# A change to a kernel

A Trainium2 kernel in raw Bass. Each change is traced through the code before it is run; then its result is given, and at the end why.

## The inputs

The reference program's inputs, by name, type and shape:

~~~text
L0_attn_a_hidden_states: float32 [8, 1024, 256]
L0_attn_a_mu_x: float32 [256]
L0_attn_a_W_x1: float32 [160, 256]
L0_attn_a_W_x2: float32 [256, 160]
L0_attn_a_x_bias: float32 [5, 256]
L0_attn_a_W_r: float32 [128, 256]
L0_attn_a_W_k: float32 [128, 256]
L0_attn_a_W_v: float32 [256, 256]
L0_attn_a_W_g: float32 [256, 256]
L0_attn_a_A_w: float32 [64, 256]
L0_attn_a_B_w: float32 [128, 64]
L0_attn_a_b_w: float32 [128]
L0_attn_a_bonus: float32 [4, 32]
L0_attn_a_gn_weight: float32 [256]
L0_attn_a_gn_bias: float32 [256]
L0_attn_a_W_o: float32 [256, 256]
L0_attn_b_Wqkv: float32 [256, 768]
L0_attn_b_bqkv: float32 [768]
L0_attn_b_Wout: float32 [256, 256]
L0_attn_b_bout: float32 [256]
L0_ffn_fast_b: float32 [16, 16]
L0_ffn_w_fc: float32 [1024, 256]
L0_ffn_w_proj: float32 [256, 1024]
L0_ffn_u: float32 [1024, 16]
L0_ffn_v: float32 [16, 256]
L0_ffn_gate: float32 []
~~~

## The kernel

This version passes the check below. Parts that the changes do not touch are left out, as marked.

~~~python
import math
from contextlib import ExitStack
import numpy as np
from concourse import mybir
F32 = mybir.dt.float32
F32R = mybir.dt.float32r
ALU = mybir.AluOpType
ACT = mybir.ActivationFunctionType
AX = mybir.AxisListType
P = 128
BATCH, SEQ, DIM = 8, 1024, 256
KT = DIM // P
TOKENS = BATCH * SEQ
TILES = TOKENS // P
BANK = 512
CHUNK = BANK
CT = CHUNK // P
CHUNKS = TOKENS // CHUNK
EPS = 1e-5
HEADS_A, KD, VD, LOWRANK, GATERANK, MIXES = 4, 128, 256, 32, 64, 5
HK, HV = KD // HEADS_A, VD // HEADS_A
SUB = 32
DIAG = 6
TREE = 7
HIDDEN, RANK = 1024, 16
HT = HIDDEN // P
HEADS, HD, GROUP = 16, 16, 4
GROUPS = HEADS // GROUP
QB = SEQ // P
HALVES = SEQ // BANK
MAIN = 3 * HD
BIASROWS = 4 * QB
SHIFTROW = 96
STACK = SHIFTROW + 2
def round12(a):
    m, e = np.frexp(np.asarray(a, np.float64))
    return np.ldexp(np.rint(m * 4096) / 4096, e).astype(np.float32)
def hi_lo(a):
    hi = round12(a)
    return hi, round12(a - hi)
def slopes():
    start = 2 ** (-2 ** (-(math.log2(HEADS) - 3)))
    return np.asarray([start ** i for i in range(HEADS)], dtype=np.float32)
SLOPE_LO = [h for h in range(HEADS) if hi_lo(slopes()[h])[1] != 0]
def constants():
    c = {"c_ident": np.eye(P, dtype=np.float32)}
    s, t = np.arange(P)[:, None] % SUB, np.arange(SUB)[None, :]
    parts = [s == t]
    for level in range(DIAG - 1):
        m = 1 << level
        parts.append((s // (2 * m) == t // (2 * m)) & (s // m % 2 == 0) & (t // m % 2 == 1))
    c["c_mask"] = np.stack(parts, 1).astype(np.float32).reshape(P, DIAG * SUB)
    q = np.arange(SEQ)
    picked = (q[None, :] // P == np.arange(QB)[:, None]).astype(np.float32)
    c["c_qbias"] = np.concatenate([picked * (q % P)] * 2 + [picked] * 2).astype(np.float32)
    i, j = np.arange(QB)[:, None], q[None, :] // P
    sign = np.sign(i - j)
    near = np.arange(P)
    kbias, diag = [], []
    for h, slope in enumerate(slopes().astype(np.float64)):
        a, b = hi_lo(-slope * sign), hi_lo(slope * (sign * (q % P) - P * np.abs(i - j)))
        kbias.append(np.concatenate([a[0], a[1], b[0], b[1]]))
        d = hi_lo(-slope * np.abs(near[:, None] - near[None, :]))
        diag += [d[0]] + [d[1]] * (h in SLOPE_LO)
    c["c_kbias"] = np.stack(kbias)
    c["c_diag"] = np.stack(diag, 1)
    return {k: np.ascontiguousarray(v) for k, v in c.items()}
class Queue:
    def __init__(self, sem):
        self.sem, self.items, self.count, self.reached = sem, [], 0, {}
    def do(self, issue):
        self.items.append([issue, None, 0])
    def wait(self, *tokens):
        for sem, value in tokens:
            if self.reached.get(sem.name, 0) < value:
                self.reached[sem.name] = value
                self.items.append([None, sem, value])
    def mark(self):
        last = self.items[-1]
        if last[1] is None:
            self.count += 1
            last[1], last[2] = self.sem, 1
            self.marked = (self.sem, self.count)
        return self.marked
    def emit(self, engine):
        for issue, sem, value in self.items:
            if issue is None:
                engine.wait_ge(sem, value)
            elif sem is None:
                issue(engine)
            else:
                issue(engine).then_inc(sem, value)
        self.items = []
class Lane:
    def __init__(self, sem):
        self.sem, self.count = sem, 0
    def start(self, queue, out, in_):
        self.count += 16
        queue.items.append([lambda e: e.dma_start(out, in_), self.sem, 16])
        return (self.sem, self.count)
class Slot:
    def __init__(self, buf):
        self.buf, self.read = buf, ()
class Ring:
    def __init__(self, bufs):
        self.slots, self.n = [Slot(b) for b in bufs], 0
    def take(self):
        self.n += 1
        return self.slots[(self.n - 1) % len(self.slots)]
def matmul(pe, out, lhsT, rhs, start=True, stop=True, tile=None):
    if tile is None:
        pe.do(lambda e: e.matmul(out, lhsT, rhs, start=start, stop=stop))
    else:
        pe.do(lambda e: e.matmul(out, lhsT, rhs, start=start, stop=stop, tile_position=tile))
def transpose(pe, out, in_, ident):
    pe.do(lambda e: e.transpose(out, in_, ident))
def activation(act, out, in_, func, bias=0.0, scale=1.0):
    act.do(lambda e: e.activation(out, in_, func, bias=bias, scale=scale))
def copy(q, out, in_):
    q.do(lambda e: e.tensor_copy(out, in_))
def act_copy(act, out, in_):
    act.do(lambda e: e.activation(out, in_, ACT.Copy))
def tensor2(q, out, a, b, op):
    q.do(lambda e: e.tensor_tensor(out, a, b, op))
def scalar2(q, out, in_, s1, s2, op0, op1):
    q.do(lambda e: e.tensor_scalar(out, in_, s1, s2, op0, op1))
def scalar1(q, out, in_, s1, op0):
    q.do(lambda e: e.tensor_scalar(out, in_, s1, None, op0))
def fused(dve, out, in0, scalar, in1, op0, op1):
    dve.do(lambda e: e.scalar_tensor_tensor(out=out, in0=in0, scalar=scalar, in1=in1, op0=op0, op1=op1))
def reduce(dve, out, in_, op, negate=False, absolute=False):
    dve.do(lambda e: e.tensor_reduce(out, in_, axis=AX.X, op=op, negate=negate, apply_absolute_value=absolute))
def memset(q, out, value):
    q.do(lambda e: e.memset(out, value))
def spread(ap, n):
    return ap.unsqueeze(len(ap.shape)).to_broadcast(list(ap.shape) + [n])
def token_tiles(dram):
    return dram.rearrange("b (t p) c -> p (b t) c", p=P)
def words(ap):
    return ap.bitcast(F32)
class Pipeline:
    def __init__(self):
        self.steps = {}
    def together(self, *stages):
        running = [[s[0], s[1], 0, s[2] if len(s) > 2 else 1.0] for s in stages if s is not None]
        while running:
            stage = min(running, key=lambda r: (r[2] + 0.5) / (self.steps.get(r[0], 16) * r[3]))
            if next(stage[1], running) is running:
                self.steps[stage[0]] = max(stage[2], 1)
                running.remove(stage)
            stage[2] += 1
class Core:
    def __init__(self, nc, ctx):
        self.nc = nc
        sem = lambda n: ctx.enter_context(nc.semaphore(n))
        self.pe, self.act, self.dve = Queue(sem("pe_done")), Queue(sem("act_done")), Queue(sem("dve_done"))
        self.pool, self.sp = Queue(sem("pool_done")), Queue(sem("sp_done"))
        self.banks = ctx.enter_context(nc.psum_tensor("banks", [P, 8, BANK], F32))
    def run(self):
        with self.nc.Block() as block:
            block.sync(self.sp.emit)
            block.tensor(self.pe.emit)
            block.scalar(self.act.emit)
            block.vector(self.dve.emit)
            block.gpsimd(self.pool.emit)
class Normalizer:
    def __init__(self, core, sb, name, tiles):
        self.core, self.tiles = core, tiles
        self.stats = sb(f"{name}_stats", [P, tiles, 6])
        self.mean_var = sb(f"{name}_mean_var", [P, tiles, 2])
        self.rstd = sb(f"{name}_rstd", [P, tiles])
        self.minus_half = sb(f"{name}_minus_half", [P, tiles])
        memset(core.pool, self.minus_half[:, :], -0.5)
        self.ready = core.pool.mark()
        self.applied = ()
    def statistics(self, x, arrived):
        dve, pool = self.core.dve, self.core.pool
        dve.wait(*arrived, *self.applied)
        for i in range(self.tiles):
            dve.do(lambda e, i=i: e.bn_stats(self.stats[:, i, :], x[:, i, :]))
        dve.wait(dve.mark())
        for i in range(self.tiles):
            dve.do(lambda e, i=i: e.bn_aggr(self.mean_var[:, i, :], self.stats[:, i, :]))
        pool.wait(self.ready, dve.mark())
        scalar1(pool, self.rstd[:, :], self.mean_var[:, :, 1], EPS, ALU.add)
        pool.wait(pool.mark())
        tensor2(pool, self.rstd[:, :], self.rstd[:, :], self.minus_half[:, :], ALU.pow)
        return pool.mark()
    def scale(self, out, x, i):
        scalar2(self.core.dve, out, x[:, i, :], self.mean_var[:, i, 0:1], self.rstd[:, i:i + 1],
                ALU.subtract, ALU.mult)
def recurrent_mixer(core, x_in, x_out, d):
    nc, pe, act, dve, pool, sp, banks = core.nc, core.pe, core.act, core.dve, core.pool, core.sp, core.banks
    with ExitStack() as ctx:
        sb = lambda n, s, dt=F32: ctx.enter_context(nc.sbuf_tensor("a_" + n, s, dt))
        lane = lambda n: Lane(ctx.enter_context(nc.semaphore("a_" + n)))
        C2 = 2 * SUB
        X_BUFS = 5
        ident, mask = sb("ident", [P, P]), sb("mask", [P, DIAG * SUB])
# ... lines 200 to 207 left out
        xs = [sb(f"x{i}", [P, CT, DIM]) for i in range(X_BUFS)]
# ... lines 209 to 225 left out
        diag = sb("diag", [P, HEADS_A, SUB])
        pair = Ring([sb(f"pair{i}", [P, HEADS_A, P]) for i in range(2)])
# ... lines 228 to 232 left out
        sums, rstd, half = sb("sums", [P, CT * HEADS_A]), sb("rstd", [P, CT * HEADS_A]), sb("half", [P, CT * HEADS_A])
        weights = lane("weights")
        loads, stores = [lane(f"load{i}") for i in range(X_BUFS)], [lane(f"store{i}") for i in range(X_BUFS)]
# ... lines 236 to 240 left out
        done = {}
        got = lambda what, c: done.get((what, c), ())
        def load_x(c):
            if c < CHUNKS:
                sp.wait(*got("stored", c - X_BUFS))
                done["x", c] = (loads[c % X_BUFS].start(sp, xs[c % X_BUFS][:, :, :],
                                                        token_tiles(x_in)[:, c * CT:(c + 1) * CT, :]),)
# ... lines 248 to 262 left out
        loaded = weights.start(sp, gn_b[:, :], d["gn_bias"].partition_broadcast(P))
# ... lines 264 to 271 left out
        for e in (pe, act, dve, pool):
            e.wait(loaded, zeroed)
        bank = lambda i: banks[:, i, :]
        front, back = Ring([bank(0), bank(1)]), Ring([bank(2), bank(3)])
# ... lines 276 to 328 left out
            def mix_in(n):
                s = mix.take()
                for kt in range(KT):
                    b = front.take()
                    pe.wait(z_done, *b.read)
                    matmul(pe, b.buf, w_x2[:, n, kt * P:(kt + 1) * P], z[:, n * LOWRANK // P, :])
                    dve.wait(pe.mark(), *s.read)
                    fused(dve, s.buf[:, kt, :], b.buf, x_bias[:, n, kt:kt + 1], delta[:, kt, :], ALU.add, ALU.mult)
                    b.read = (dve.mark(),)
                pool.wait(dve.mark())
                tensor2(pool, s.buf[:, :, :], s.buf[:, :, :], xt[:, :, 1:], ALU.add)
                return s, pool.mark()
            def project(w, s, mixed, rows=P):
                b = front.take()
                pe.wait(mixed, *b.read)
                for kt in range(KT):
                    matmul(pe, b.buf[0:rows, :], w[:, kt, :], s.buf[:, kt, :], kt == 0, kt == KT - 1)
                s.read = (pe.mark(),)
                return b, pe.mark()
# ... lines 348 to 403 left out
        def recur(c):
# ... lines 405 to 436 left out
            def pair_products(i):
# ... lines 438 to 470 left out
                products.read = (dve.mark(), act.mark())
                act.wait(turned, *keys.read)
                act_copy(act, keys.buf[:, :], b.buf[:, 0:P])
                b.read = (act.mark(),)
# ... lines 475 to 529 left out
        def finish(c):
# ... lines 531 to 573 left out
            for i in range(CT):
                b = back.take()
                pe.wait(turned, *b.read)
                for kt in range(KT):
                    matmul(pe, b.buf[:, 0:DIM], o_t[:, kt, i * P:(i + 1) * P], w_o[:, kt, :], kt == 0, kt == KT - 1)
# ... lines 579 to 585 left out
            done["stored", c] = (stores[c % X_BUFS].start(sp, token_tiles(x_out)[:, c * CT:(c + 1) * CT, :], x[:, :, :]),)
# ... lines 587 to 594 left out
def feed_forward(core, x_in, x_out, d, tag):
    nc, pe, act, dve, pool, sp, banks = core.nc, core.pe, core.act, core.dve, core.pool, core.sp, core.banks
    with ExitStack() as ctx:
        sb = lambda n, s, dt=F32: ctx.enter_context(nc.sbuf_tensor(f"{tag}_{n}", s, dt))
        lane = lambda n: Lane(ctx.enter_context(nc.semaphore(f"{tag}_{n}")))
        COPIES = 3
        ROWS = COPIES * SUB
        ident = sb("ident", [P, P])
# ... lines 603 to 617 left out
        X_BUFS = 4
        xs = [sb(f"x{i}", [P, CT, DIM]) for i in range(X_BUFS)]
# ... lines 620 to 631 left out
        weights = lane("weights")
# ... lines 633 to 638 left out
        loaded = weights.start(sp, gate[:, :], d["gate"].to_broadcast([P, 1]))
# ... lines 640 to 643 left out
        for e in (pe, act, dve, pool):
            e.wait(loaded, zeroed)
        def ternary(w, rows, cols, scale, out_t):
            reduce(dve, scale[:, 0:rows], w[:, :, :], ALU.add, absolute=True)
# ... lines 648 to 686 left out
        for kt in range(KT):
# ... lines 688 to 699 left out
        for kt in range(KT):
            b = front.take()
            dve.wait(*( () if kt == 0 else (pe.mark(),)))
            scalar1(dve, diagonal[:, :], ident[:, :], scale_proj[:, kt:kt + 1], ALU.mult)
            pe.wait(dve.mark(), *b.read)
# ... lines 705 to 710 left out
        done = {}
        got = lambda what, c: done.get((what, c), ())
        loads, stores = [lane(f"load{i}") for i in range(X_BUFS)], [lane(f"store{i}") for i in range(X_BUFS)]
        def load_x(c):
            if c < CHUNKS:
                sp.wait(*got("stored", c - X_BUFS))
                done["x", c] = (loads[c % X_BUFS].start(sp, xs[c % X_BUFS][:, :, :],
                                                        token_tiles(x_in)[:, c * CT:(c + 1) * CT, :]),)
# ... lines 719 to 801 left out
            done["stored", c] = (stores[c % X_BUFS].start(sp, token_tiles(x_out)[:, c * CT:(c + 1) * CT, :], x[:, :, :]),)
# ... lines 803 to 805 left out
        for c in range(-1, CHUNKS):
            pipeline.together(("down", down(c)) if c >= 0 else None, ("up", up(c + 1)) if c + 1 < CHUNKS else None)
        for s in stores:
            sp.wait((s.sem, s.count))
        core.run()
def attention(core, x_in, x_out, d):
    nc, pe, act, dve, pool, sp, banks = core.nc, core.pe, core.act, core.dve, core.pool, core.sp, core.banks
    with ExitStack() as ctx:
        sb = lambda n, s, dt=F32: ctx.enter_context(nc.sbuf_tensor("b_" + n, s, dt))
        lane = lambda n: Lane(ctx.enter_context(nc.semaphore("b_" + n)))
        GW = GROUP * HD
        VW = HD + 1
        SLOT = P // GROUP
        ident, ident_r = sb("ident", [P, P]), sb("ident_r", [P, P], F32R)
        tables = sb("tables", [P, HEADS + len(SLOPE_LO), P], F32R)
        w_qk = sb("w_qk", [P, KT, GROUPS, 2 * GW])
        w_v, w_out = sb("w_v", [P, KT, DIM]), sb("w_out", [P, KT, DIM])
        b_qk, scale_qk = sb("b_qk", [P, GROUPS]), sb("scale_qk", [P, 1])
        b_v, b_out = sb("b_v", [P, DIM]), sb("b_out", [P, DIM])
        SETS = 3
        q_stack = sb("q_stack", [STACK, SETS * GROUP, SEQ], F32R)
        k_stack = sb("k_stack", [STACK, SETS * GROUP, SEQ], F32R)
        X_BUFS = 2
        AHEAD = 1.3
        xs = [sb(f"x{i}", [P, QB, DIM]) for i in range(X_BUFS)]
        xn = Ring([sb(f"xn{i}", [P, DIM]) for i in range(2)])
        xn_ts = [sb(f"xn_t{i}", [P, KT, SEQ]) for i in range(2)]
        qk = Ring([sb("qk", [P, BANK])])
        qk_hi, qk_lo = sb("qk_hi", [P, SEQ], F32R), sb("qk_lo", [P, SEQ], F32R)
        vs = [sb(f"v{i}", [P, QB, HEADS, VW]) for i in range(2)]
        half_max = sb("half_max", [P, GROUP * QB, HALVES])
        row_max = sb("row_max", [P, 2, GROUP * QB])
        shift = sb("shift", [2 * GROUP * QB, P], F32R)
        p_t = Ring([sb(f"p_t{i}", [P, 2, BANK]) for i in range(3)])
        pv = sb("pv", [P, BANK])
        recip = sb("recip", [P, CT * GROUP])
        att = sb("att", [P, QB, DIM])
        att_t = Ring([sb(f"att_t{i}", [P, KT, P]) for i in range(2)])
        shift_dram = [nc.dram_tensor(f"b_shift_dram{i}", (2, GROUP, SEQ), F32R, kind="Internal").ap() for i in range(2)]
        scores = Ring([banks[:, 0:2, :], banks[:, 2:4, :]])
        values = Slot(banks[:, 4, :])
        misc = Ring([banks[:, i, :] for i in (5, 6, 7)])
        norm = Normalizer(core, sb, "norm", QB)
        weights, tables_lane = lane("weights"), lane("tables")
        memset(pool, words(q_stack[:, :, :]), 0.0)
        memset(dve, words(k_stack[:, :, :]), 0.0)
        dve.wait(dve.mark())
        memset(dve, words(k_stack[SHIFTROW:STACK, :, :]), 1.0)
        pool.wait(pool.mark(), dve.mark())
        for s in range(SETS * GROUP):
            tables_lane.start(pool, q_stack[MAIN:MAIN + BIASROWS, s, :], d["c_qbias"])
        tables_lane.start(pool, tables[:, :, :], d["c_diag"])
        k_bias = nc.dram_tensor("b_k_bias", (HEADS, BIASROWS, SEQ), F32R, kind="Internal").ap()
        cast = tables_lane.start(pool, k_bias, d["c_kbias"])
        weights.start(sp, ident[:, :], d["c_ident"])
        for kt in range(KT):
            rows = d["Wqkv"][kt * P:(kt + 1) * P, :]
            for part in range(2):
                weights.start(sp, w_qk[:, kt, :, part * GW:(part + 1) * GW],
                              rows[:, part * DIM:(part + 1) * DIM].rearrange("p (g n) -> p g n", g=GROUPS))
            weights.start(sp, w_v[:, kt, :], rows[:, 2 * DIM:3 * DIM])
        weights.start(sp, w_out[:, :, :], d["Wout"].rearrange("(k p) n -> p k n", p=P))
        for g in range(GROUPS):
            for part in range(2):
                lo = part * DIM + g * GW
                weights.start(sp, b_qk[part * GW:(part + 1) * GW, g:g + 1],
                              d["bqkv"][lo:lo + GW].rearrange("(p a) -> p a", a=1))
        weights.start(sp, b_v[:, :], d["bqkv"][2 * DIM:3 * DIM].partition_broadcast(P))
        loaded = weights.start(sp, b_out[:, :], d["bout"].partition_broadcast(P))
        memset(dve, scale_qk[0:GW, :], HD ** -0.5)
        memset(dve, scale_qk[GW:P, :], 1.0)
        for v in vs:
            memset(dve, v[:, :, :, HD:VW], 1.0)
        filled = pool.mark()
        memset(dve, values.buf, 0.0)
        for e in (pe, act, dve, pool, sp):
            e.wait(loaded, cast, filled, dve.mark())
        copy(dve, ident_r[:, :], ident[:, :])
        pe.wait(dve.mark())
        done = {}
        got = lambda what, g: done.get((what, g), ())
        stack_lane = [lane(f"stack{i}") for i in range(SETS)]
        shift_out, shift_in = lane("shift_out"), [lane(f"shift_in{i}") for i in range(2)]
        loads, stores = [lane(f"load{i}") for i in range(X_BUFS)], [lane(f"store{i}") for i in range(X_BUFS)]
        def load_x(b):
            if b < BATCH:
                sp.wait(*got("stored", b - X_BUFS))
                done["x", b] = (loads[b % X_BUFS].start(sp, xs[b % X_BUFS][:, :, :],
                                                        token_tiles(x_in)[:, b * QB:(b + 1) * QB, :]),)
        def table(h):
            at = h + sum(other < h for other in SLOPE_LO)
            return [tables[:, at + i, :] for i in range(1 + (h in SLOPE_LO))]
        def add_block_bias(out, h):
            parts = table(h)
            for n, t in enumerate(parts):
                matmul(pe, out, ident_r[:, :], t, False, n == len(parts) - 1)
        def normalize(b):
            x, xn_t = xs[b % X_BUFS], xn_ts[b % 2]
            rstd_done = norm.statistics(x, got("x", b))
            dve.wait(rstd_done)
            yield
            for i in range(0, QB, 2):
                scaled = []
                for j in range(2):
                    s = xn.take()
                    dve.wait(*s.read)
                    norm.scale(s.buf[:, :], x, i + j)
                    scaled.append((s, dve.mark()))
                yield
                m = misc.take()
                pe.wait(*m.read)
                for j, (s, done_scaling) in enumerate(scaled):
                    pe.wait(done_scaling)
                    for kt in range(KT):
                        at = (kt * 2 + j) * P
                        transpose(pe, m.buf[:, at:at + P], s.buf[:, kt * P:(kt + 1) * P], ident[:, :])
                    s.read = (pe.mark(),)
                act.wait(pe.mark(), *got("projected", b - 2), *got("v_made", b - 2))
                act_copy(act, xn_t[:, :, i * P:(i + 2) * P], m.buf.rearrange("p (k n) -> p k n", k=KT))
                m.read = (act.mark(),)
                yield
            norm.applied = (dve.mark(),)
            done["xn", b] = (act.mark(),)
        def make_values(b):
            xn_t, v = xn_ts[b % 2], vs[b % 2]
            by_head = lambda ap: ap.rearrange("p (h n) -> p h n", n=HD)
            pe.wait(*got("xn", b))
            for i in range(QB):
                m = misc.take()
                pe.wait(*m.read)
                for kt in range(KT):
                    matmul(pe, m.buf[:, 0:DIM], xn_t[:, kt, i * P:(i + 1) * P], w_v[:, kt, :],
                           kt == 0, kt == KT - 1)
                dve.wait(pe.mark(), *got("scored", (b - 1) * GROUPS - 1))
                tensor2(dve, v[:, i, :, 0:HD], by_head(m.buf[:, 0:DIM]), by_head(b_v[:, :]), ALU.add)
                m.read = (dve.mark(),)
                yield
            done["v_made", b] = (pe.mark(), dve.mark())
        def make_stacks(g):
            b, hg, slot0 = g // GROUPS, g % GROUPS, g % SETS * GROUP
            xn_t = xn_ts[b % 2]
            pe.wait(*got("xn", b))
            for half in range(HALVES):
                m, s, cols = misc.take(), qk.take(), slice(half * BANK, (half + 1) * BANK)
                pe.wait(*m.read)
                for kt in range(KT):
                    matmul(pe, m.buf, w_qk[:, kt, hg, :], xn_t[:, kt, cols], kt == 0, kt == KT - 1)
                dve.wait(pe.mark(), *s.read)
                scalar2(dve, s.buf[:, :], m.buf, b_qk[:, hg:hg + 1], scale_qk[:, 0:1], ALU.add, ALU.mult)
                m.read = (dve.mark(),)
                act.wait(dve.mark(), *got("stacked", g - 1))
                act_copy(act, qk_hi[:, cols], s.buf[:, :])
                pool.wait(act.mark(), *got("stacked", g - 1))
                tensor2(pool, qk_lo[:, cols], s.buf[:, :], qk_hi[:, cols].bitcast(F32), ALU.subtract)
                s.read = (pool.mark(),)
                yield
            done["qk", g] = (pe.mark(),)
            if hg == GROUPS - 1:
                done["projected", b] = (pe.mark(),)
            sp.wait(act.mark(), pool.mark(), *got("scored", g - SETS))
            for i in range(GROUP):
                s, rows_q = slot0 + i, slice(i * HD, (i + 1) * HD)
                rows_k = slice(GW + i * HD, GW + (i + 1) * HD)
                for at, (qpart, kpart) in enumerate(((qk_hi, qk_hi), (qk_hi, qk_lo), (qk_lo, qk_hi))):
                    to = slice(at * HD, (at + 1) * HD)
                    stack_lane[g % SETS].start(sp, words(q_stack[to, s, :]), words(qpart[rows_q, :]))
                    stack_lane[g % SETS].start(sp, words(k_stack[to, s, :]), words(kpart[rows_k, :]))
                stacked = stack_lane[g % SETS].start(sp, words(k_stack[MAIN:MAIN + BIASROWS, s, :]), words(k_bias[hg * GROUP + i]))
            done["stacked", g] = (stacked,)
        def find_maxima(g):
            hg, slot0 = g % GROUPS, g % SETS * GROUP
            pe.wait(*got("stacked", g))
            for i in range(GROUP):
                for qb in range(QB):
                    s = slot0 + i
                    for half in range(HALVES):
                        m = misc.take()
                        pe.wait(*m.read)
                        here = qb // CT == half
                        matmul(pe, m.buf, q_stack[0:SHIFTROW, s, qb * P:(qb + 1) * P],
                               k_stack[0:SHIFTROW, s, half * BANK:(half + 1) * BANK], True, not here)
                        if here:
                            at = qb % CT * P
                            add_block_bias(m.buf[:, at:at + P], hg * GROUP + i)
                        dve.wait(pe.mark(), *got("max", g - 1))
                        reduce(dve, half_max[:, i * QB + qb, half:half + 1], m.buf, ALU.max, negate=True)
                        m.read = (dve.mark(),)
                    yield
            dve.wait(dve.mark(), *got("turned", g - 1))
            reduce(dve, row_max[:, 0, :], half_max[:, :, :], ALU.min)
            done["max", g] = (dve.mark(),)
            dve.wait(dve.mark())
            copy(dve, row_max[:, 1, :], row_max[:, 0, :])
            m = misc.take()
            pe.wait(dve.mark(), *m.read)
            rows = 2 * GROUP * QB
            transpose(pe, m.buf[0:rows, 0:P], row_max[:, :, :].rearrange("p a n -> p (a n)"), ident[:, :])
            done["turned", g] = (pe.mark(),)
            act.wait(pe.mark(), *got("shift_out", g - 1))
            act_copy(act, shift[:, :], m.buf[0:rows, 0:P])
            dve.wait(act.mark())
            lo = slice(rows // 2, rows)
            tensor2(dve, shift[lo, :], m.buf[lo, 0:P], shift[lo, :].bitcast(F32), ALU.subtract)
            m.read = (dve.mark(),)
            sp.wait(dve.mark(), *got("shift_in", g - 2))
            out = shift_out.start(sp, words(shift_dram[g % 2].rearrange("a h (b n) -> (a h b) n", n=P)), words(shift[:, :]))
            done["shift_out", g] = (out,)
            sp.wait(out)
            done["shift_in", g] = (shift_in[g % 2].start(sp, words(q_stack[SHIFTROW:STACK, slot0:slot0 + GROUP, :]), words(shift_dram[g % 2])),)
        def attend(g):
            b, hg, slot0 = g // GROUPS, g % GROUPS, g % SETS * GROUP
            v = vs[b % 2]
            pe.wait(*got("shift_in", g), *got("v_made", b))
            for half in range(HALVES):
                qcols, pending = slice(half * BANK, (half + 1) * BANK), []
                def weigh(kb, halves_of_group):
                    if kb == 0:
                        pe.wait(*values.read)
                    for slot, exped in halves_of_group:
                        pe.wait(exped)
                    for i in range(GROUP):
                        slot = halves_of_group[i // 2][0]
                        matmul(pe, values.buf[i * SLOT:i * SLOT + VW, :], v[:, kb, hg * GROUP + i, :],
                               slot.buf[:, i % 2, :], kb == 0, kb == QB - 1, tile=(0, i * SLOT))
                    for slot, _ in halves_of_group:
                        slot.read = (pe.mark(),)
                for kb in range(QB):
                    made = []
                    for pair in range(2):
                        sc = scores.take()
                        pe.wait(*sc.read)
                        for j in range(2):
                            i = pair * 2 + j
                            here = kb // CT == half
                            matmul(pe, sc.buf[:, j, :], k_stack[0:STACK, slot0 + i, kb * P:(kb + 1) * P],
                                   q_stack[0:STACK, slot0 + i, qcols], True, not here)
                            if here:
                                at = kb % CT * P
                                add_block_bias(sc.buf[:, j, at:at + P], hg * GROUP + i)
                        if pair == 0 and pending:
                            scored = pe.mark()
                            weigh(*pending.pop())
                        else:
                            scored = pe.mark()
                        s = p_t.take()
                        act.wait(scored, *s.read)
                        activation(act, s.buf[:, :, :], sc.buf, ACT.Exp)
                        sc.read = (act.mark(),)
                        made.append((s, act.mark()))
                        yield
                    pending.append((kb, made))
                weigh(*pending.pop())
                if half == HALVES - 1:
                    done["scored", g] = (pe.mark(),)
                act.wait(pe.mark(), *got("pv_read", 0))
                act_copy(act, pv[:, :], values.buf)
                values.read = (act.mark(),)
                m = misc.take()
                pe.wait(act.mark(), *m.read)
                for i in range(CT):
                    transpose(pe, m.buf[:, i * P:(i + 1) * P], pv[:, i * P:(i + 1) * P], ident[:, :])
                done["pv_read", 0] = (pe.mark(),)
                slots = m.buf.rearrange("p (t h n) -> p t h n", t=CT, h=GROUP)
                dve.wait(pe.mark(), *got("att_read", b - 1), *got("normalized", 0))
                dve.do(lambda e, slots=slots: e.reciprocal(recip[:, :].rearrange("p (t h) -> p t h", t=CT), slots[:, :, :, HD]))
                dve.wait(dve.mark())
                tensor2(dve, att[:, half * CT:(half + 1) * CT, hg * GW:(hg + 1) * GW].rearrange("p t (h n) -> p t h n", n=HD),
                        slots[:, :, :, 0:HD], spread(recip[:, :].rearrange("p (t h) -> p t h", t=CT), HD), ALU.mult)
                m.read = done["normalized", 0] = (dve.mark(),)
                yield
            if hg == GROUPS - 1:
                pe.wait(dve.mark())
                turned = []
                for i in range(QB + 1):
                    if i < QB:
                        m, t = misc.take(), att_t.take()
                        pe.wait(*m.read)
                        for kt in range(KT):
                            transpose(pe, m.buf[:, kt * P:(kt + 1) * P], att[:, i, kt * P:(kt + 1) * P], ident[:, :])
                        act.wait(pe.mark(), *t.read)
                        act_copy(act, t.buf[:, :, :], m.buf[:, 0:DIM].rearrange("p (k n) -> p k n", k=KT))
                        m.read = (act.mark(),)
                        done["att_read", b] = (pe.mark(),)
                        turned.append((t, act.mark()))
                        if i == 0:
                            continue
                    t, copied = turned[i - 1]
                    m = misc.take()
                    pe.wait(copied, *m.read)
                    for kt in range(KT):
                        matmul(pe, m.buf[:, 0:DIM], t.buf[:, kt, :], w_out[:, kt, :], kt == 0, kt == KT - 1)
                    t.read = (pe.mark(),)
                    tile = xs[b % X_BUFS][:, i - 1, :]
                    dve.wait(pe.mark())
                    tensor2(dve, tile, tile, m.buf[:, 0:DIM], ALU.add)
                    m.read = (dve.mark(),)
                    pool.wait(dve.mark())
                    tensor2(pool, tile, tile, b_out[:, :], ALU.add)
                    yield
                sp.wait(pool.mark())
                done["stored", b] = (stores[b % X_BUFS].start(sp, token_tiles(x_out)[:, b * QB:(b + 1) * QB, :],
                                                              xs[b % X_BUFS][:, :, :]),)
        load_x(0)
        groups = BATCH * GROUPS
        pipeline = Pipeline()
        for g in range(1 - GROUPS, groups):
            b, last = (g - 1) // GROUPS + 1, g % GROUPS == GROUPS - 1
            if g % GROUPS == 0:
                load_x(b + 1)
            pipeline.together(
                (f"attend{last}", attend(g)) if g >= 0 else None,
                ("maxima", find_maxima(g + 1), AHEAD) if 0 <= g + 1 < groups else None,
                ("stacks", make_stacks(g + 2), 3 * AHEAD) if 0 <= g + 2 < groups else None,
                ("values", make_values(b)) if last and b < BATCH else None,
                ("normalize", normalize(b)) if g % GROUPS == 1 and b < BATCH else None)
        for s in stores:
            sp.wait((s.sem, s.count))
        core.run()
def build(nc, d, out):
    with ExitStack() as ctx:
        core = Core(nc, ctx)
        between = [nc.dram_tensor(f"x{i}", (BATCH, SEQ, DIM), F32, kind="Internal").ap() for i in range(3)]
        recurrent_mixer(core, d["hidden_states"], between[0], d)
        feed_forward(core, between[0], between[1], d, "ffn1")
        attention(core, between[1], between[2], d)
        feed_forward(core, between[2], out, d, "ffn2")
BY_PARTITION = ("mu_x", "x_bias")
TRANSPOSED = ("W_x1", "W_x2", "W_r", "W_k", "W_v", "W_g", "A_w", "B_w", "W_o", "fast_b")
def lay_out(name, a):
    a = np.asarray(a)
    if name in TRANSPOSED:
        a = a.T
    if name in BY_PARTITION:
        a = np.moveaxis(a.reshape(a.shape[:-1] + (-1, P)), -1, 0)
    return np.ascontiguousarray(a.reshape(1, 1) if a.ndim == 0 else a)
def kernel(**inputs):
# ... lines 1142 to 1145 left out
    for name, a in list(inputs.items()) + list(constants().items()):
# ... lines 1147 to 1149 left out
        d[short] = nc.dram_tensor(short, a.shape, mybir.dt.from_np(a.dtype), kind="ExternalInput").ap()
    out = nc.dram_tensor("out", (BATCH, SEQ, DIM), F32, kind="ExternalOutput").ap()
# ... lines 1152 to 1154 left out
~~~

## The check

Each version is built for the chip and then run in the instruction-level simulator with its race detector on. The run must end, and the outputs must be finite and agree with the reference within bounds. A version can fail by a data race, a semaphore race, a deadlock, NaN or inf, wrong values, a read of memory that it has not written, or a refusal by the build. The simulator fills memory that was never written with NaN and refuses most reads of bytes that still belong to an earlier tile.

## Change 1, to the kernel above

~~~diff
--- before.py
+++ after.py
@@ -3,6 +3,7 @@
 import numpy as np
 from concourse import mybir
 F32 = mybir.dt.float32
+BF16 = mybir.dt.bfloat16
 F32R = mybir.dt.float32r
 ALU = mybir.AluOpType
 ACT = mybir.ActivationFunctionType
@@ -32,16 +33,23 @@
 BIASROWS = 4 * QB
 SHIFTROW = 96
 STACK = SHIFTROW + 2
-def round12(a):
+def rounded(a, bits):
     m, e = np.frexp(np.asarray(a, np.float64))
-    return np.ldexp(np.rint(m * 4096) / 4096, e).astype(np.float32)
+    return np.ldexp(np.rint(m * 2 ** bits) / 2 ** bits, e).astype(np.float32)
 def hi_lo(a):
-    hi = round12(a)
-    return hi, round12(a - hi)
+    hi = rounded(a, 12)
+    return hi, rounded(a - hi, 12)
+def thirds(a):
+    parts = [rounded(a, 8)]
+    while len(parts) < 3 and np.any(parts[0] != a):
+        parts.append(rounded(a - sum(p.astype(np.float64) for p in parts), 8))
+    return parts
 def slopes():
     start = 2 ** (-2 ** (-(math.log2(HEADS) - 3)))
     return np.asarray([start ** i for i in range(HEADS)], dtype=np.float32)
-SLOPE_LO = [h for h in range(HEADS) if hi_lo(slopes()[h])[1] != 0]
+def block_bias(h):
+    near = np.arange(P)
+    return thirds(-float(slopes()[h]) * np.abs(near[:, None] - near[None, :]))
 def constants():
     c = {"c_ident": np.eye(P, dtype=np.float32)}
     s, t = np.arange(P)[:, None] % SUB, np.arange(SUB)[None, :]
@@ -52,18 +60,18 @@
     c["c_mask"] = np.stack(parts, 1).astype(np.float32).reshape(P, DIAG * SUB)
     q = np.arange(SEQ)
     picked = (q[None, :] // P == np.arange(QB)[:, None]).astype(np.float32)
-    c["c_qbias"] = np.concatenate([picked * (q % P)] * 2 + [picked] * 2).astype(np.float32)
+    c["c_qrows"] = np.concatenate([picked * (q % P)] * 2 + [picked] * 2 +
+                                  [np.zeros((SHIFTROW - MAIN - BIASROWS, SEQ))]).astype(np.float32)
+    c["c_krows"] = np.repeat([0.0, 1.0], [SHIFTROW - MAIN - BIASROWS, STACK - SHIFTROW])[:, None] \
+        .repeat(SEQ, 1).astype(np.float32)
     i, j = np.arange(QB)[:, None], q[None, :] // P
     sign = np.sign(i - j)
-    near = np.arange(P)
-    kbias, diag = [], []
-    for h, slope in enumerate(slopes().astype(np.float64)):
+    kbias = []
+    for slope in slopes().astype(np.float64):
         a, b = hi_lo(-slope * sign), hi_lo(slope * (sign * (q % P) - P * np.abs(i - j)))
         kbias.append(np.concatenate([a[0], a[1], b[0], b[1]]))
-        d = hi_lo(-slope * np.abs(near[:, None] - near[None, :]))
-        diag += [d[0]] + [d[1]] * (h in SLOPE_LO)
     c["c_kbias"] = np.stack(kbias)
-    c["c_diag"] = np.stack(diag, 1)
+    c["c_block"] = np.stack([part for h in range(HEADS) for part in block_bias(h)], 1)
     return {k: np.ascontiguousarray(v) for k, v in c.items()}
 class Queue:
     def __init__(self, sem):
@@ -816,8 +824,9 @@
         GW = GROUP * HD
         VW = HD + 1
         SLOT = P // GROUP
-        ident, ident_r = sb("ident", [P, P]), sb("ident_r", [P, P], F32R)
-        tables = sb("tables", [P, HEADS + len(SLOPE_LO), P], F32R)
+        ident, ident_b = sb("ident", [P, P]), sb("ident_b", [P, P], BF16)
+        first_table = np.cumsum([0] + [len(block_bias(h)) for h in range(HEADS)]).tolist()
+        tables = sb("tables", [P, first_table[-1], P], BF16)
         w_qk = sb("w_qk", [P, KT, GROUPS, 2 * GW])
         w_v, w_out = sb("w_v", [P, KT, DIM]), sb("w_out", [P, KT, DIM])
         b_qk, scale_qk = sb("b_qk", [P, GROUPS]), sb("scale_qk", [P, 1])
@@ -836,7 +845,7 @@
         half_max = sb("half_max", [P, GROUP * QB, HALVES])
         row_max = sb("row_max", [P, 2, GROUP * QB])
         shift = sb("shift", [2 * GROUP * QB, P], F32R)
-        p_t = Ring([sb(f"p_t{i}", [P, 2, BANK]) for i in range(3)])
+        p_t = Ring([sb(f"p_t{i}", [P, 2, BANK]) for i in range(4)])
         pv = sb("pv", [P, BANK])
         recip = sb("recip", [P, CT * GROUP])
         att = sb("att", [P, QB, DIM])
@@ -846,17 +855,13 @@
         values = Slot(banks[:, 4, :])
         misc = Ring([banks[:, i, :] for i in (5, 6, 7)])
         norm = Normalizer(core, sb, "norm", QB)
-        weights, tables_lane = lane("weights"), lane("tables")
-        memset(pool, words(q_stack[:, :, :]), 0.0)
-        memset(dve, words(k_stack[:, :, :]), 0.0)
-        dve.wait(dve.mark())
-        memset(dve, words(k_stack[SHIFTROW:STACK, :, :]), 1.0)
-        pool.wait(pool.mark(), dve.mark())
-        for s in range(SETS * GROUP):
-            tables_lane.start(pool, q_stack[MAIN:MAIN + BIASROWS, s, :], d["c_qbias"])
-        tables_lane.start(pool, tables[:, :, :], d["c_diag"])
+        weights, bias_lane, tables_lane = lane("weights"), lane("bias"), lane("tables")
         k_bias = nc.dram_tensor("b_k_bias", (HEADS, BIASROWS, SEQ), F32R, kind="Internal").ap()
-        cast = tables_lane.start(pool, k_bias, d["c_kbias"])
+        bias_cast = bias_lane.start(pool, k_bias, d["c_kbias"])
+        every_slot = lambda ap: ap.unsqueeze(1).to_broadcast([ap.shape[0], SETS * GROUP, SEQ])
+        tables_lane.start(pool, q_stack[MAIN:SHIFTROW, :, :], every_slot(d["c_qrows"]))
+        tables_lane.start(pool, k_stack[MAIN + BIASROWS:STACK, :, :], every_slot(d["c_krows"]))
+        tables_cast = tables_lane.start(pool, tables[:, :, :], d["c_block"])
         weights.start(sp, ident[:, :], d["c_ident"])
         for kt in range(KT):
             rows = d["Wqkv"][kt * P:(kt + 1) * P, :]
@@ -878,9 +883,9 @@
             memset(dve, v[:, :, :, HD:VW], 1.0)
         filled = pool.mark()
         memset(dve, values.buf, 0.0)
-        for e in (pe, act, dve, pool, sp):
-            e.wait(loaded, cast, filled, dve.mark())
-        copy(dve, ident_r[:, :], ident[:, :])
+        for e in (pe, act, dve, pool):
+            e.wait(loaded, filled, dve.mark())
+        copy(dve, ident_b[:, :], ident[:, :])
         pe.wait(dve.mark())
         done = {}
         got = lambda what, g: done.get((what, g), ())
@@ -892,13 +897,9 @@
                 sp.wait(*got("stored", b - X_BUFS))
                 done["x", b] = (loads[b % X_BUFS].start(sp, xs[b % X_BUFS][:, :, :],
                                                         token_tiles(x_in)[:, b * QB:(b + 1) * QB, :]),)
-        def table(h):
-            at = h + sum(other < h for other in SLOPE_LO)
-            return [tables[:, at + i, :] for i in range(1 + (h in SLOPE_LO))]
         def add_block_bias(out, h):
-            parts = table(h)
-            for n, t in enumerate(parts):
-                matmul(pe, out, ident_r[:, :], t, False, n == len(parts) - 1)
+            for n in range(first_table[h], first_table[h + 1]):
+                matmul(pe, out, ident_b[:, :], tables[:, n, :], False, n == first_table[h + 1] - 1)
         def normalize(b):
             x, xn_t = xs[b % X_BUFS], xn_ts[b % 2]
             rstd_done = norm.statistics(x, got("x", b))
@@ -936,7 +937,7 @@
                 for kt in range(KT):
                     matmul(pe, m.buf[:, 0:DIM], xn_t[:, kt, i * P:(i + 1) * P], w_v[:, kt, :],
                            kt == 0, kt == KT - 1)
-                dve.wait(pe.mark(), *got("scored", (b - 1) * GROUPS - 1))
+                dve.wait(pe.mark(), *got("weighed", (b - 1) * GROUPS - 1))
                 tensor2(dve, v[:, i, :, 0:HD], by_head(m.buf[:, 0:DIM]), by_head(b_v[:, :]), ALU.add)
                 m.read = (dve.mark(),)
                 yield
@@ -962,7 +963,7 @@
             done["qk", g] = (pe.mark(),)
             if hg == GROUPS - 1:
                 done["projected", b] = (pe.mark(),)
-            sp.wait(act.mark(), pool.mark(), *got("scored", g - SETS))
+            sp.wait(bias_cast, act.mark(), pool.mark(), *got("scored", g - SETS))
             for i in range(GROUP):
                 s, rows_q = slot0 + i, slice(i * HD, (i + 1) * HD)
                 rows_k = slice(GW + i * HD, GW + (i + 1) * HD)
@@ -974,7 +975,7 @@
             done["stacked", g] = (stacked,)
         def find_maxima(g):
             hg, slot0 = g % GROUPS, g % SETS * GROUP
-            pe.wait(*got("stacked", g))
+            pe.wait(tables_cast, *got("stacked", g))
             for i in range(GROUP):
                 for qb in range(QB):
                     s = slot0 + i
@@ -1012,26 +1013,85 @@
             done["shift_out", g] = (out,)
             sp.wait(out)
             done["shift_in", g] = (shift_in[g % 2].start(sp, words(q_stack[SHIFTROW:STACK, slot0:slot0 + GROUP, :]), words(shift_dram[g % 2])),)
+        weighing, tails = [], []
+        def weigh():
+            g, half, kb, made = weighing.pop(0)
+            hg, v = g % GROUPS, vs[g // GROUPS % 2]
+            if kb == 0:
+                pe.wait(*values.read)
+            pe.wait(*(exponentials for _, exponentials in made))
+            for i in range(GROUP):
+                slot = made[i // 2][0]
+                matmul(pe, values.buf[i * SLOT:i * SLOT + VW, :], v[:, kb, hg * GROUP + i, :],
+                       slot.buf[:, i % 2, :], kb == 0, kb == QB - 1, tile=(0, i * SLOT))
+            for slot, _ in made:
+                slot.read = (pe.mark(),)
+            if kb == QB - 1:
+                done["weighed", g] = (pe.mark(),)
+                act.wait(pe.mark(), *got("pv_read", 0))
+                act_copy(act, pv[:, :], values.buf)
+                values.read = (act.mark(),)
+                tails.append(conclude(g, half, act.mark()))
+        def advance_tail():
+            if tails and next(tails[0], tails) is tails:
+                tails.pop(0)
+        def conclude(g, half, copied):
+            b, hg = g // GROUPS, g % GROUPS
+            m = misc.take()
+            pe.wait(copied, *m.read)
+            for i in range(CT):
+                transpose(pe, m.buf[:, i * P:(i + 1) * P], pv[:, i * P:(i + 1) * P], ident[:, :])
+            done["pv_read", 0] = (pe.mark(),)
+            slots = m.buf.rearrange("p (t h n) -> p t h n", t=CT, h=GROUP)
+            dve.wait(pe.mark(), *got("att_read", b - 1), *got("normalized", 0))
+            dve.do(lambda e: e.reciprocal(recip[:, :].rearrange("p (t h) -> p t h", t=CT), slots[:, :, :, HD]))
+            dve.wait(dve.mark())
+            tensor2(dve, att[:, half * CT:(half + 1) * CT, hg * GW:(hg + 1) * GW].rearrange("p t (h n) -> p t h n", n=HD),
+                    slots[:, :, :, 0:HD], spread(recip[:, :].rearrange("p (t h) -> p t h", t=CT), HD), ALU.mult)
+            m.read = done["normalized", 0] = (dve.mark(),)
+            yield
+            if (hg, half) != (GROUPS - 1, HALVES - 1):
+                return
+            pe.wait(*done["normalized", 0])
+            turned = []
+            for i in range(QB + 1):
+                if i < QB:
+                    m, t = misc.take(), att_t.take()
+                    pe.wait(*m.read)
+                    for kt in range(KT):
+                        transpose(pe, m.buf[:, kt * P:(kt + 1) * P], att[:, i, kt * P:(kt + 1) * P], ident[:, :])
+                    act.wait(pe.mark(), *t.read)
+                    act_copy(act, t.buf[:, :, :], m.buf[:, 0:DIM].rearrange("p (k n) -> p k n", k=KT))
+                    m.read = (act.mark(),)
+                    done["att_read", b] = (pe.mark(),)
+                    turned.append((t, act.mark()))
+                    if i == 0:
+                        continue
+                t, copied = turned[i - 1]
+                m = misc.take()
+                pe.wait(copied, *m.read)
+                for kt in range(KT):
+                    matmul(pe, m.buf[:, 0:DIM], t.buf[:, kt, :], w_out[:, kt, :], kt == 0, kt == KT - 1)
+                t.read = (pe.mark(),)
+                tile = xs[b % X_BUFS][:, i - 1, :]
+                dve.wait(pe.mark())
+                tensor2(dve, tile, tile, m.buf[:, 0:DIM], ALU.add)
+                m.read = (dve.mark(),)
+                pool.wait(dve.mark())
+                tensor2(pool, tile, tile, b_out[:, :], ALU.add)
+                yield
+            sp.wait(pool.mark())
+            done["stored", b] = (stores[b % X_BUFS].start(sp, token_tiles(x_out)[:, b * QB:(b + 1) * QB, :],
+                                                          xs[b % X_BUFS][:, :, :]),)
+            load_x(b + 2)
         def attend(g):
             b, hg, slot0 = g // GROUPS, g % GROUPS, g % SETS * GROUP
-            v = vs[b % 2]
             pe.wait(*got("shift_in", g), *got("v_made", b))
             for half in range(HALVES):
-                qcols, pending = slice(half * BANK, (half + 1) * BANK), []
-                def weigh(kb, halves_of_group):
-                    if kb == 0:
-                        pe.wait(*values.read)
-                    for slot, exped in halves_of_group:
-                        pe.wait(exped)
-                    for i in range(GROUP):
-                        slot = halves_of_group[i // 2][0]
-                        matmul(pe, values.buf[i * SLOT:i * SLOT + VW, :], v[:, kb, hg * GROUP + i, :],
-                               slot.buf[:, i % 2, :], kb == 0, kb == QB - 1, tile=(0, i * SLOT))
-                    for slot, _ in halves_of_group:
-                        slot.read = (pe.mark(),)
+                qcols = slice(half * BANK, (half + 1) * BANK)
                 for kb in range(QB):
                     made = []
-                    for pair in range(2):
+                    for pair in range(GROUP // 2):
                         sc = scores.take()
                         pe.wait(*sc.read)
                         for j in range(2):
@@ -1042,82 +1102,34 @@
                             if here:
                                 at = kb % CT * P
                                 add_block_bias(sc.buf[:, j, at:at + P], hg * GROUP + i)
-                        if pair == 0 and pending:
-                            scored = pe.mark()
-                            weigh(*pending.pop())
-                        else:
-                            scored = pe.mark()
                         s = p_t.take()
-                        act.wait(scored, *s.read)
+                        act.wait(pe.mark(), *s.read)
                         activation(act, s.buf[:, :, :], sc.buf, ACT.Exp)
                         sc.read = (act.mark(),)
                         made.append((s, act.mark()))
-                        yield
-                    pending.append((kb, made))
-                weigh(*pending.pop())
-                if half == HALVES - 1:
-                    done["scored", g] = (pe.mark(),)
-                act.wait(pe.mark(), *got("pv_read", 0))
-                act_copy(act, pv[:, :], values.buf)
-                values.read = (act.mark(),)
-                m = misc.take()
-                pe.wait(act.mark(), *m.read)
-                for i in range(CT):
-                    transpose(pe, m.buf[:, i * P:(i + 1) * P], pv[:, i * P:(i + 1) * P], ident[:, :])
-                done["pv_read", 0] = (pe.mark(),)
-                slots = m.buf.rearrange("p (t h n) -> p t h n", t=CT, h=GROUP)
-                dve.wait(pe.mark(), *got("att_read", b - 1), *got("normalized", 0))
-                dve.do(lambda e, slots=slots: e.reciprocal(recip[:, :].rearrange("p (t h) -> p t h", t=CT), slots[:, :, :, HD]))
-                dve.wait(dve.mark())
-                tensor2(dve, att[:, half * CT:(half + 1) * CT, hg * GW:(hg + 1) * GW].rearrange("p t (h n) -> p t h n", n=HD),
-                        slots[:, :, :, 0:HD], spread(recip[:, :].rearrange("p (t h) -> p t h", t=CT), HD), ALU.mult)
-                m.read = done["normalized", 0] = (dve.mark(),)
-                yield
-            if hg == GROUPS - 1:
-                pe.wait(dve.mark())
-                turned = []
-                for i in range(QB + 1):
-                    if i < QB:
-                        m, t = misc.take(), att_t.take()
-                        pe.wait(*m.read)
-                        for kt in range(KT):
-                            transpose(pe, m.buf[:, kt * P:(kt + 1) * P], att[:, i, kt * P:(kt + 1) * P], ident[:, :])
-                        act.wait(pe.mark(), *t.read)
-                        act_copy(act, t.buf[:, :, :], m.buf[:, 0:DIM].rearrange("p (k n) -> p k n", k=KT))
-                        m.read = (act.mark(),)
-                        done["att_read", b] = (pe.mark(),)
-                        turned.append((t, act.mark()))
-                        if i == 0:
-                            continue
-                    t, copied = turned[i - 1]
-                    m = misc.take()
-                    pe.wait(copied, *m.read)
-                    for kt in range(KT):
-                        matmul(pe, m.buf[:, 0:DIM], t.buf[:, kt, :], w_out[:, kt, :], kt == 0, kt == KT - 1)
-                    t.read = (pe.mark(),)
-                    tile = xs[b % X_BUFS][:, i - 1, :]
-                    dve.wait(pe.mark())
-                    tensor2(dve, tile, tile, m.buf[:, 0:DIM], ALU.add)
-                    m.read = (dve.mark(),)
-                    pool.wait(dve.mark())
-                    tensor2(pool, tile, tile, b_out[:, :], ALU.add)
+                        if pair == 0:
+                            yield
+                    if weighing:
+                        weigh()
+                    weighing.append((g, half, kb, made))
                     yield
-                sp.wait(pool.mark())
-                done["stored", b] = (stores[b % X_BUFS].start(sp, token_tiles(x_out)[:, b * QB:(b + 1) * QB, :],
-                                                              xs[b % X_BUFS][:, :, :]),)
+                    advance_tail()
+            done["scored", g] = (pe.mark(),)
         load_x(0)
+        load_x(1)
         groups = BATCH * GROUPS
         pipeline = Pipeline()
         for g in range(1 - GROUPS, groups):
             b, last = (g - 1) // GROUPS + 1, g % GROUPS == GROUPS - 1
-            if g % GROUPS == 0:
-                load_x(b + 1)
             pipeline.together(
-                (f"attend{last}", attend(g)) if g >= 0 else None,
+                ("attend", attend(g)) if g >= 0 else None,
                 ("maxima", find_maxima(g + 1), AHEAD) if 0 <= g + 1 < groups else None,
                 ("stacks", make_stacks(g + 2), 3 * AHEAD) if 0 <= g + 2 < groups else None,
                 ("values", make_values(b)) if last and b < BATCH else None,
                 ("normalize", normalize(b)) if g % GROUPS == 1 and b < BATCH else None)
+        weigh()
+        while tails:
+            advance_tail()
         for s in stores:
             sp.wait((s.sem, s.count))
         core.run()
~~~

### Trace

1. Hunks, in the diff's order.
   - A `BF16` name is added.
   - `round12` becomes `rounded(a, bits)`; `thirds` and `block_bias` are added and `SLOPE_LO` goes.
   - `c_qbias` becomes `c_qrows`; `c_krows` is new; `c_diag` becomes `c_block`.
   - `ident_r` becomes `ident_b`, `tables` becomes bf16, and `p_t` goes from 3 to 4 slots.
   - Both stack memsets go. Broadcast DMAs fill rows 48:96 of `q_stack` and 80:98 of `k_stack`. `k_bias` gets its own lane.
   - The setup wait loses `cast` and loses `sp`.
   - `add_block_bias` walks `first_table`.
   - `make_values` waits `weighed`; `make_stacks` adds `bias_cast`; `find_maxima` adds `tables_cast`.
   - `weigh`, `advance_tail` and `conclude` become shared and deferred; `attend` shrinks.
   - `load_x` moves to the start and into the tail; a drain follows the loop.

2. Are the constants shaped right? `c_qrows` has 4·8 + (96−48−32) = 48 rows, matching `q_stack[MAIN:SHIFTROW]`. `c_krows` has 16 zeros and 2 ones, 18 rows, matching 80:98. `every_slot` gives [rows, 12, 1024], the shape of the destination; only the source repeats. The issuer is pool, and the Trainium skill's DMA page allows casts only there, so f32 to f32r and f32 to bf16 are legal.

3. Does bf16 lose the bias? Slopes are 2^(−i/2). For the 8 even heads, slope times 0..127 needs 7 bits, so `parts[0]` equals `a` and one table results. The 8 odd heads get three 8-bit parts, about 24 bits, as fine as the former two 12-bit parts. Each part fits a bf16 significand exactly. `first_table[-1]` = 8 + 24 = 32. Both operands of the matmul are bf16, the output is fp32 PSUM, and `stop` falls on the last part. Values hold.

4. Space per partition: tables go from 24·128·4 = 12288 to 32·128·2 = 8192, identity from 512 to 256, and `p_t` gains 4096. The net is −256 bytes, so nothing grows.

5. Who writes each stack row before the first read? `find_maxima` reads rows 0:96. In q, 0:48 come from the stack DMAs (three parts of 16) and 48:96 from `c_qrows`. In k, 0:48 come likewise, 48:80 from `k_bias`, and 80:96 from `c_krows`. `attend` also reads 96:98: k from `c_krows`, q from `shift_in`, awaited by `pe.wait(*got("shift_in", g), ...)`. No row stays unwritten. Writers touch disjoint partitions, so the missing memsets leave no write-write pair.

6. Are those writers awaited? Three DMAs on `tables_lane` total 48, and `pe.wait(tables_cast, ...)` waits 48, the full sum; the skill's warning about intermediate counts does not bite. `find_maxima(0)` is issued at g = −1, before `attend(0)`, so PE's later reads are covered. `bias_lane` reaches 16, and sp waits it before copying `k_bias`.

7. Removed waits. `filled = pool.mark()` finds a DMA as pool's last item and returns `self.marked`, the `minus_half` memset: a valid token. sp without the setup wait only loads `xs`, then waits act, pool and `bias_cast` before its stack copies. `ident_b` is written by dve after `loaded`, and `pe.wait(dve.mark())` follows.

8. Can `p_t` be overwritten early? kb 0 takes slots 0, 1; kb 1 takes 2, 3; then `weigh()` pops kb 0 and sets their `read`; kb 2 takes 0, 1 with that token. A middle trip, kb 5, takes slots 2, 3, freed by kb 3's weigh during kb 4. The rhythm runs unbroken over halves and groups, since each trip pops one entry and appends one.

9. Bank 4 and `pv`. kb 7 of half 0 is weighed in trip kb 0 of half 1; then act copies to `pv` and sets `values.read`; kb 0 of the new half is weighed one trip later and waits it. Could the next `pv` copy be issued before `conclude` recorded `pv_read`? A short tail runs its first step after the same trip's yield. A long tail takes 10 advances: one for normalization, eight for i = 1..8, one to store. It begins at kb 0 of the next group and ends at kb 1 of half 1. Meanwhile kb 0 of half 1 copies `pv` again, awaiting the `pv_read` from the long tail's own first step. The new short tail starts at kb 2, long before the following copy. The suspicion ends there.

10. `att` and `recip`. Tails are first in, first out, so the next batch's first `tensor2` into `att` is issued after the long tail's last transposes. `dve.wait(..., *got("att_read", b - 1), ...)` then holds the last token. `slots` is bound once per generator, so the late lambda reads the right bank. `misc` slots receive their `read` before every yield.

11. `scored` now precedes the last weigh of the group. Its remaining reader is `make_stacks`, which overwrites only the stacks; every score matmul has been marked and, by the skill's TensorE page, matmuls complete in program order. The `v` hazard moved to `weighed`: `make_values(b)` runs at g = 4b−1 and needs group 4b−5, finally weighed at g = 4b−4. For b = 2 that is group 3, weighed at g = 4, read at g = 7. The half-0 value has been overwritten by then.

12. x reuse. For b = 0, `load_x(2)` is issued at g = 4, half 1, kb 1, after `done["stored", 0]`; `normalize(2)` runs at g = 5 and finds `("x", 2)`. The store follows `pool.wait(dve.mark())` and `sp.wait(pool.mark())`. Does a trailing pool wait make that mark stale? Every pool wait is followed by an op before its stage yields, so the mark is at or after the tail's add.

13. Last trips: after g = 31 one entry remains; `weigh()` takes it, the tail drains, `load_x(9)` does nothing, and the stores are awaited. Deadlock: each wait names a token issued earlier in the same Python order, so no cycle exists.

14. Unseen: uses of `round12` in left-out lines, and `kernel`'s treatment of constants; the verdict does not rest on them. The riskiest new access is act's copy into `pv` while a long tail is queued; `act.wait(pe.mark(), *got("pv_read", 0))`, with the tail's first step already issued, closes it. The forecast is that the version will pass.

Verdict before the run: it passes the check (chance of passing: 89 in 100).

### Result

The version passed the check.

## Why change 1 passed

A near version failed with a semaphore race:

~~~text
SemaphoreRace: SP (I-19180) waits for semaphore $126 b_tables >= 16, which can be met by Pool (I-42751) (incremented it to 16) and also by Pool (I-42754) (incremented it to 64): on hardware the wait may pass after either.
~~~

From that version to this one:

~~~diff
--- before.py
+++ after.py
@@ -856,7 +856,7 @@
         misc = Ring([banks[:, i, :] for i in (5, 6, 7)])
         norm = Normalizer(core, sb, "norm", QB)
-        weights, tables_lane = lane("weights"), lane("tables")
+        weights, bias_lane, tables_lane = lane("weights"), lane("bias"), lane("tables")
         k_bias = nc.dram_tensor("b_k_bias", (HEADS, BIASROWS, SEQ), F32R, kind="Internal").ap()
-        bias_cast = tables_lane.start(pool, k_bias, d["c_kbias"])
+        bias_cast = bias_lane.start(pool, k_bias, d["c_kbias"])
         every_slot = lambda ap: ap.unsqueeze(1).to_broadcast([ap.shape[0], SETS * GROUP, SEQ])
         tables_lane.start(pool, q_stack[MAIN:SHIFTROW, :, :], every_slot(d["c_qrows"]))
~~~

`make_stacks` now waits for the `k_bias` cast alone. In this version `bias_cast = bias_lane.start(pool, k_bias, d["c_kbias"])` is the only DMA on its lane, so 16 is that semaphore's final value and only that DMA can bring it there. `tables_lane` keeps three DMAs, and `pe.wait(tables_cast, ...)` asks for 48, its full count.

In the near version `bias_cast` came from `tables_lane`, which then carried four DMAs, 64 in all. SP's wait for `b_tables >= 16`, likely `sp.wait(bias_cast, ...)`, asked for a partial count. The message names two Pool instructions that can meet it: I-42751, which brought the count to 16 (likely the `k_bias` cast), and I-42754, which brought it to 64 (likely the `c_block` cast).

The rule is in the message, and the Trainium skill's DMA page gives the mechanism: a DMA's increments come from engines that finish independently, so with several DMAs in flight on one semaphore a later one's early increments can fill the count. On a chip SP could then copy `k_bias` before it had landed (not run).

The trace in hindsight. The forecast was right. Step 6 decided it: it sets the wait of 48 against the three DMAs on `tables_lane`, and the wait of 16 against `bias_lane`, each a full count. It does not spell out that a shared lane would have made 16 a partial value, and step 14 ranked the `pv` copy as the riskiest access instead. Step 1 miscounts when it says that both stack memsets go: the diff removes three, one on `q_stack` and two on `k_stack`; nothing later rests on that count. The result settles, for the simulator, the doubts about the removed memsets, the deferred tails and the moved `weighed` token. Step 14 named the left-out lines (`round12` uses, `kernel`) and rested nothing on them.

To carry over. When a change waits for one DMA out of several started on the same lane with no wait between them, count everything that lane's semaphore receives: the awaited value must be the full sum of the DMAs in flight, or the awaited DMA needs its own semaphore.
